# A change to a kernel

A Trainium2 kernel in Tile for eight cores. Each change is traced through the code before it is run; then its result is given, and at the end why.

## The inputs

From the reference program:

~~~python
kernel_name = 'mk_prb_d1_jaxref_r4_faa65b'
~~~

The reference program's inputs, by name, type and shape, before any split over the cores:

~~~text
L0_attn_x: bfloat16 [16, 512, 256]
L0_attn_Wq: bfloat16 [512, 256]
L0_attn_Wkv_down: bfloat16 [64, 256]
L0_attn_Wk_up: bfloat16 [512, 64]
L0_attn_Wv_up: bfloat16 [512, 64]
L0_attn_Wo: bfloat16 [256, 512]
L0_ffn_w_gate: bfloat16 [704, 256]
L0_ffn_w_up: bfloat16 [704, 256]
L0_ffn_w_down: bfloat16 [256, 704]
~~~

## The kernel

This version passes the check below.

~~~python
import concourse.bass as bass
from concourse import mybir
from concourse.kernels.custom_comms.mesh import tile_mesh_allgather_device
from concourse.libnrt import PhysicalAddress, get_dma_mask_from_physical, logical_to_physical_core_id
F32 = mybir.dt.float32
F16 = mybir.dt.float16
BF = mybir.dt.bfloat16
I32 = mybir.dt.int32
U16 = mybir.dt.uint16
A = mybir.AluOpType
AF = mybir.ActivationFunctionType
X = mybir.AxisListType.X
ALL = ("core_a", "core_b", "hbm")
GROUPS = [list(range(8))]
NT = 8
NH = 16
P1 = 3
ET = mybir.EngineType
MANUAL = {ET.SP}
NORM_ON_ACT = range(8)
def input_shard_spec():
    return {
        "L0_attn_x": (ALL, None, None),
        "L0_ffn_w_gate": (("core_a", "core_b"), "hbm"),
        "L0_ffn_w_up": (("core_a", "core_b"), "hbm"),
        "L0_ffn_w_down": (ALL, None),
    }
def gather_on_rank0(tc, cc, recv, out, mine):
    for arm in tc.SwitchCoreId([mybir.EngineType.Pool]):
        me = arm.logical % 8
        phys = [logical_to_physical_core_id(arm.logical - me + r, arm.node_id_4, trn_type="TRN2") for r in range(8)]
        masks = [get_dma_mask_from_physical(p, phys[0]) for p in phys]
        to = PhysicalAddress.from_phys(phys[0])
        cc.remote_dma(out[:, me], mine, remote_sem=recv, pid=to.pnc, routing_id=to.rid, dma_engine_mask=masks[me])
        if me == 0:
            cc.wait_inc(recv, sum(m.bit_count() for m in masks), acquire=[out])
def v16(ap):
    return ap.rearrange("p (b j) -> p b j", j=16)
def ajb(ap):
    return ap.rearrange("p (a j b) -> p a j b", a=4, j=16)
def bc(ap):
    return ap.rearrange("p (a b) -> p a b", a=4)[:, :, None, :].to_broadcast([128, 4, 16, 11])
MAGIC = 1.5 * 2.0**22
S14 = 2.0**14
def fp4_round(nc, y):
    yu = y.bitcast(U16)
    nc.vector.tensor_scalar(yu, yu, 255, None, A.add)
    nc.vector.tensor_scalar(yu, yu, 0xFE00, None, A.bitwise_and)
def fp4_exponent(nc, y, e):
    nc.vector.tensor_scalar(e.bitcast(I32), y.bitcast(I32), 0x7F800000, None, A.bitwise_and)
    nc.vector.tensor_scalar(e, e, 1.0, MAGIC, A.max, A.mult)
def fp4_grid(nc, y, e, y3, out, scale_bc):
    nc.gpsimd.tensor_tensor(y, y, e, A.add)
    nc.gpsimd.tensor_tensor(y, y, e, A.subtract)
    return nc.gpsimd.tensor_tensor(out, y3, scale_bc, A.mult)
def kernel(tc, ins, outs):
    nc = tc.nc
    out = outs[0]
    x = ins["L0_attn_x"]
    with (
        tc.sbuf_pool(name="const", bufs=1) as cp,
        tc.sbuf_pool(name="work", bufs=2) as wp,
        tc.sbuf_pool(name="pexp", bufs=3) as ep,
        tc.psum_pool(name="psA", bufs=2) as pA,
        tc.psum_pool(name="psB", bufs=3) as pB,
        tc.psum_pool(name="psC", bufs=3) as pC,
        tc.manual_schedule(engines=MANUAL),
    ):
        due, clock = [], [0]
        def later(n, f, *a):
            due.append((clock[0] + n, f, a))
        def tick():
            now = [d for d in due if d[0] <= clock[0]]
            due[:] = [d for d in due if d[0] > clock[0]]
            for _, f, a in now:
                f(*a)
            clock[0] += 1
        warm = cp.tile([128, 512], BF, name="warm")
        nc.vector.memset(warm[:], 0.0)
        neg = cp.tile([1, 512], F16, name="neg")
        nc.vector.memset(neg[:], -1.0)
        LT = [cp.tile([128, 1024], F16, name=f"LT{i}") for i in range(2)]
        QA = [cp.tile([128, 8, 512], F16, name=f"QA{i}") for i in range(2)]
        LR = [slice(0, 64), slice(64, 128)]
        ZR = [slice(64, 128), slice(0, 64)]
        OR = [slice(64, 65), slice(0, 1)]
        wz = warm[:].bitcast(F16)
        for i, eng in enumerate((nc.vector, nc.gpsimd)):
            eng.memset(LT[i][ZR[i], :], 0.0)
            eng.memset(QA[i][ZR[i], 0:1, :], 0.0)
        def neg_rows():
            for i in range(2):
                nc.sync.dma_start(
                    out=LT[i][OR[i], :].rearrange("p (a n) -> p a n", a=2),
                    in_=neg[:, None, :].to_broadcast([1, 2, 512]),
                )
        def zero_qa(g, n):
            for i in range(2):
                nc.sync.dma_start(out=QA[i][ZR[i], g : g + n, :], in_=wz[ZR[i], None, :].to_broadcast([64, n, 512]))
        xb = cp.tile([128, NT, 256], BF, name="xb")
        xf = x[:, :, :].rearrange("b (t p) d -> p (b t) d", p=128)
        nc.sync.dma_start(out=xb[:, 0:2, :], in_=xf[:, 0:2, :])
        nc.scalar.dma_start(out=xb[:, 2:4, :], in_=xf[:, 2:4, :])
        wkv = cp.tile([64, 256], BF, name="wkv")
        nc.scalar.dma_start(out=wkv[:], in_=ins["L0_attn_Wkv_down"][:, :])
        wk = cp.tile([128, 4, 64], BF, name="wk")
        nc.scalar.dma_start(out=wk[:], in_=ins["L0_attn_Wk_up"][:, :].rearrange("(k p) m -> p k m", p=128))
        wq = cp.tile([128, 4, 256], BF, name="wq")
        nc.scalar.dma_start(out=wq[:], in_=ins["L0_attn_Wq"][:, :].rearrange("(k p) m -> p k m", p=128))
        for i in range(2, 4):
            nc.sync.dma_start(out=xb[:, 2 * i : 2 * i + 2, :], in_=xf[:, 2 * i : 2 * i + 2, :])
        wgu = cp.tile([88, 4, 128], BF, name="wgu")
        nc.sync.dma_start(out=wgu[:, 0:2, :], in_=ins["L0_ffn_w_gate"][:, :].rearrange("(h p) c -> p h c", p=88))
        nc.sync.dma_start(out=wgu[:, 2:4, :], in_=ins["L0_ffn_w_up"][:, :].rearrange("(h p) c -> p h c", p=88))
        wd = cp.tile([32, 704], BF, name="wd")
        nc.sync.dma_start(out=wd[:], in_=ins["L0_ffn_w_down"][:, :])
        neg_rows()
        zero_qa(1, 3)
        wv = cp.tile([128, 4, 64], BF, name="wv")
        nc.sync.dma_start(out=wv[:], in_=ins["L0_attn_Wv_up"][:, :].rearrange("(k p) m -> p k m", p=128))
        wo = cp.tile([128, 2, 512], BF, name="wo")
        nc.sync.dma_start(out=wo[:], in_=ins["L0_attn_Wo"][:, :].rearrange("(k p) m -> p k m", p=128))
        zero_qa(4, 4)
        mhalf = cp.tile([128, 4], F32, name="mhalf")
        nc.vector.memset(mhalf[:], -0.5)
        idf = cp.tile([128, 128], F32, name="idf")
        nc.gpsimd.memset(idf[:], 0.0)
        nc.gpsimd.affine_select(
            out=idf[:], in_=idf[:], compare_op=A.not_equal, fill=1.0, base=0,
            pattern=[[-1, 128]], channel_multiplier=1,
        )
        idh = cp.tile([128, 128], F16, name="idh")
        idb = cp.tile([128, 128], BF, name="idb")
        dummy = cp.tile([128, 4], F32, name="dummy")
        nc.scalar.activation(dummy[:], mhalf[:], AF.Exp)
        Ln = cp.tile([128, NT, 65], F16, name="Ln")
        nc.gpsimd.memset(Ln[:, :, 64:65], 1.0)
        def warm_up(n):
            for _ in range(n):
                pwm = pB.tile([128, 512], F32, name="pwm", tag="B")
                nc.tensor.matmul(pwm[:], warm[:, 0:128], warm[:], start=True, stop=True)
        st = cp.tile([128, NT, 6], F32, name="st")
        mv = cp.tile([128, NT, 2], F32, name="mv")
        rstd = cp.tile([128, NT], F32, name="rstd")
        nmean = cp.tile([128, NT], F32, name="nmean")
        xn = cp.tile([128, NT, 256], F16, name="xn")
        xn32 = cp.tile([128, NT, 256], F32, name="xn32")
        xnT = cp.tile([128, 2, 1024], F16, name="xnT")
        def ln_stats(t0):
            for t in range(t0, t0 + 4):
                nc.vector.bn_stats(st[:, t, :], xb[:, t, :])
                if t > t0:
                    nc.vector.bn_aggr(mv[:, t - 1, :], st[:, t - 1, :])
            nc.vector.bn_aggr(mv[:, t0 + 3, :], st[:, t0 + 3, :])
        def ln_rstd(hb):
            sl = slice(4 * hb, 4 * hb + 4)
            nc.vector.tensor_scalar(rstd[:, sl], mv[:, sl, 1], 1e-5, None, A.add)
            nc.gpsimd.tensor_tensor(rstd[:, sl], rstd[:, sl], mhalf[:], A.pow)
        def ln_xn(t):
            if t >= 4:
                nc.scalar.activation(
                    xn[:, t, :], xb[:, t, :], AF.Identity, bias=nmean[:, t : t + 1], scale=rstd[:, t : t + 1]
                )
                return
            nc.vector.tensor_scalar(xn[:, t, :], xb[:, t, :], mv[:, t, 0:1], rstd[:, t : t + 1], A.subtract, A.mult)
        def ln_nmean(hb):
            sl = slice(4 * hb, 4 * hb + 4)
            nc.vector.scalar_tensor_tensor(nmean[:, sl], mv[:, sl, 0], -1.0, rstd[:, sl], A.mult, A.mult)
        def xn_transpose(hb):
            ts = range(4 * hb, 4 * hb + 4)
            for k in range(2):
                pt = pC.tile([128, 4, 128], F16, name="pt", tag="C")
                for t in ts:
                    nc.tensor.transpose(pt[:, t - 4 * hb, :], xn[:, t, k * 128 : k * 128 + 128], idh[:])
                nc.scalar.copy(xnT[:, k, hb * 512 : hb * 512 + 512], pt[:].rearrange("p a b -> p (a b)"))
        wkvT = cp.tile([128, 2, 128], F16, name="wkvT")
        Mw = cp.tile([128, 2, 4, 128], F16, name="Mw")
        def weights_qk():
            pw = pC.tile([128, 2, 64], BF, name="pw", tag="C")
            for k in range(2):
                nc.tensor.transpose(pw[:, k, :], wkv[:, k * 128 : k * 128 + 128], idb[0:64, 0:64])
            nc.scalar.copy(wkvT[:, :, 0:64], pw[:])
            nc.scalar.copy(wkvT[:, :, 64:128], pw[:])
            for par in range(2):
                pm = pA.tile([128, 2, 4, 64], F32, name="pm", tag="A")
                for mt in range(2):
                    for pr in range(4):
                        nc.tensor.matmul(
                            pm[:, mt, pr, :],
                            wq[64 * par : 64 * par + 64, pr, mt * 128 : mt * 128 + 128],
                            wk[64 * par : 64 * par + 64, pr, :],
                            start=True, stop=True,
                        )
                nc.scalar.mul(Mw[:, :, :, 64 * par : 64 * par + 64], pm[:], 0.125)
        def latents(b):
            tk = slice(b * 512, b * 512 + 512)
            pl = pC.tile([128, 512], F32, name="pl", tag="C")
            for k in range(2):
                nc.tensor.matmul(pl[:], wkvT[:, k, :], xnT[:, k, tk], start=(k == 0), stop=(k == 1))
            nc.vector.tensor_copy(LT[0][0:64, tk], pl[0:64, :])
            return lambda: nc.scalar.copy(LT[1][64:128, tk], pl[64:128, :])
        def latents_n(b):
            pn = pC.tile([128, 4, 64], F32, name="pn", tag="C")
            for t in range(4):
                for k in range(2):
                    nc.tensor.matmul(
                        pn[:, t, :], xnT[:, k, (4 * b + t) * 128 : (4 * b + t + 1) * 128], wkvT[:, k, 0:64],
                        start=(k == 0), stop=(k == 1),
                    )
            nc.scalar.copy(Ln[:, 4 * b : 4 * b + 4, 0:64], pn[:])
        def queries(g, between=None):
            b, pr = divmod(g, 4)
            pq = pC.tile([128, 512], F32, name="pq", tag="C")
            for k in range(2):
                nc.tensor.matmul(
                    pq[:], Mw[:, k, pr, :], xnT[:, k, b * 512 : b * 512 + 512], start=(k == 0), stop=(k == 1)
                )
            nc.scalar.copy(QA[0][0:64, g, :], pq[0:64, :])
            if between:
                between()
            nc.scalar.copy(QA[1][64:128, g, :], pq[64:128, :])
        wguq = cp.tile([88, 4, 128], F16, name="wguq")
        wdq = cp.tile([32, 704], F16, name="wdq")
        wsend = cp.tile([128, 544], F16, name="wsend")
        wall = cp.tile([128, 8, 544], F16, name="wall")
        nc.gpsimd.memset(wsend[64:128, 512:544], 0.0)
        wspec = {
            "gu": (88, 32, wgu[:].rearrange("p a b -> p (a b)")),
            "d": (32, 44, wd[:]),
        }
        wst = {}
        for tag, (P, NB, _) in wspec.items():
            F = NB * 16
            wst[tag] = [
                cp.tile([P, n], d, name=f"w{i}_{tag}") for i, (n, d) in enumerate(((NB, F32), (NB, F32), (F, F16)))
            ]
        def wq_scale(tag):
            P, NB, w = wspec[tag]
            nc.vector.tensor_reduce(wst[tag][0][:], v16(w), X, A.max, apply_absolute_value=True)
        def wq_inv(tag):
            P, NB, w = wspec[tag]
            am, iv, y = wst[tag]
            nc.vector.tensor_scalar(am[:], am[:], S14 / 6.0, 1e-12 * S14, A.mult, A.max)
            nc.vector.reciprocal(iv[:], am[:])
            nc.gpsimd.tensor_tensor(v16(y[:]), v16(w), iv[:, :, None].to_broadcast([P, NB, 16]), A.mult)
        def wq_round(tag):
            am, _, y = wst[tag]
            fp4_round(nc, y[:])
            if tag == "gu":
                nc.gpsimd.tensor_tensor(
                    v16(wguq[:].rearrange("p a b -> p (a b)")), v16(y[:]),
                    am[:, :, None].to_broadcast([88, 32, 16]), A.mult,
                )
            else:
                nc.vector.tensor_tensor(
                    wdq[:].rearrange("p (a j b) -> p a b j", a=4, j=16),
                    y[:].rearrange("p (a b j) -> p a b j", a=4, j=16),
                    am[:].rearrange("p (a b) -> p a b", a=4)[:, :, :, None].to_broadcast([32, 4, 11, 16]), A.mult,
                )
        def send_gu():
            pg = pC.tile([128, 4, 88], F16, name="pg", tag="C")
            for i in range(4):
                nc.tensor.transpose(pg[:, i, :], wguq[:, i, :], idh[0:88, 0:88])
            nc.vector.tensor_copy(
                wsend[:, 0:352].rearrange("p (m j b) -> p m j b", m=2, j=16),
                pg[:].rearrange("p a b -> p (a b)").rearrange("p (m b j) -> p m j b", m=2, j=16),
            )
        def send_d():
            pd = pC.tile([128, 6, 32], F16, name="pd", tag="C")
            for c in range(6):
                n = 128 if c < 5 else 64
                nc.tensor.transpose(pd[0:n, c, :], wdq[:, c * 128 : c * 128 + n], idh[0:32, 0:32])
            ds = wsend[:, 352:544].rearrange("p (c o) -> p c o", c=6)
            nc.vector.tensor_copy(ds[:, 0:5, :], pd[:, 0:5, :])
            nc.vector.tensor_copy(ds[0:64, 5, :], pd[0:64, 5, :])
            later(1, send_all)
        def send_all():
            tile_mesh_allgather_device(tc, wall[:], wsend[:], "R p f -> S p R f", replica_groups=GROUPS)
        wak = wall[:].rearrange("p (a k) n -> p a k n", k=2)
        def w_up(m, k, hf):
            return wak[:, 2 * hf : 2 * hf + 2, k, 176 * m : 176 * m + 176]
        def w_down(c):
            return wall[:, :, 352 + 32 * c : 384 + 32 * c]
        woT = cp.tile([128, 4, 256], BF, name="woT")
        BT = cp.tile([128, 4, 256], F16, name="BT")
        def weights_vo(step):
            if step == 0:
                pwo = pC.tile([128, 4, 256], BF, name="pwo", tag="C")
                for dt_ in range(4):
                    for ot in range(2):
                        nc.tensor.transpose(
                            pwo[:, dt_, ot * 128 : ot * 128 + 128], wo[:, ot, dt_ * 128 : dt_ * 128 + 128], idb[:]
                        )
                nc.scalar.copy(woT[:], pwo[:])
                return
            half = step - 1
            pb = pC.tile([128, 2, 256], F32, name="pb", tag="C")
            for par in range(2):
                ps = slice(64 * par, 64 * par + 64)
                for i in range(2):
                    pr = 2 * half + i
                    nc.tensor.matmul(pb[ps, i, :], wv[ps, pr, :], woT[ps, pr, :], start=True, stop=True)
            nc.scalar.copy(BT[:, 2 * half : 2 * half + 2, :], pb[:])
        xq = cp.tile([128, NT, 256], F16, name="xq")
        xqT = cp.tile([128, 2, 1024], F16, name="xqT")
        def normal_x(t2):
            for t in (t2, t2 + 1):
                nc.scalar.activation(
                    xn32[:, t, :], xb[:, t, :], AF.Identity, bias=nmean[:, t : t + 1], scale=rstd[:, t : t + 1]
                )
        quant_ops = {}
        fl = "p t (b j) -> p (t b) j"
        def quant_x(t2):
            d3 = xn32[:, t2 : t2 + 2, :].rearrange(fl, j=16)
            am = wp.tile([128, 32], F32, name="am_x", bufs=4)
            nc.vector.tensor_reduce(am[:], d3, X, A.max, apply_absolute_value=True)
            later(1, quant_x1, t2, d3, am)
        def quant_x1(t2, d3, am):
            nc.vector.tensor_scalar(am[:], am[:], 1.0 / 6.0, 1e-12, A.mult, A.max)
            later(1, quant_x2, t2, d3, am)
        def quant_x2(t2, d3, am):
            iv = wp.tile([128, 32], F32, name="iv_x", bufs=4)
            nc.vector.reciprocal(iv[:], am[:])
            y = wp.tile([128, 512], F32, name="y_x", bufs=3)
            nc.gpsimd.tensor_tensor(v16(y[:]), d3, iv[:, :, None].to_broadcast([128, 32, 16]), A.mult)
            later(3, quant_x3, t2, am, y)
        def quant_x3(t2, am, y):
            e = wp.tile([128, 512], F32, name="e_x")
            fp4_exponent(nc, y[:], e[:])
            quant_ops[t2] = fp4_grid(
                nc, y[:], e[:], v16(y[:]), xq[:, t2 : t2 + 2, :].rearrange(fl, j=16),
                am[:, :, None].to_broadcast([128, 32, 16]),
            )
            later(5, xq_transpose, t2)
        def xq_transpose(t2):
            px = pC.tile([128, 2, 2, 128], F16, name="px", tag="C")
            for i in range(2):
                for k in range(2):
                    nc.tensor.transpose(px[:, k, i, :], xq[:, t2 + i, k * 128 : k * 128 + 128], idh[:])
            nc.scalar.copy(xqT[:, :, t2 * 128 : t2 * 128 + 256], px[:].rearrange("p k t c -> p k (t c)"))
        On = cp.tile([128, NT, 512], F16, name="On")
        OT = cp.tile([128, 4, 1024], F16, name="OT")
        mcs, PTs, pos_ = {}, {}, {}
        def head(h):
            g, par = divmod(h, 2)
            return g, par, g // 4, g % 4
        def s_max(h, qt):
            g, par, b, pr = head(h)
            if par == 0 and qt == 0:
                mcs[g] = wp.tile([128, 2, 4], F16, name="mc", bufs=3)
            ps = pB.tile([128, 512], F32, name="ps", tag="B")
            nc.tensor.matmul(
                ps[:], QA[par][:, g, qt:512:4], LT[par][:, b * 512 : b * 512 + 512], start=True, stop=True
            )
            return g, par, qt, ps
        def s_max_reduce(g, par, qt, ps):
            nc.vector.tensor_reduce(mcs[g][:, par, qt : qt + 1], ps[:], X, A.max)
            if qt == 3:
                nc.sync.dma_start(out=QA[par][OR[par], g, :], in_=mcs[g][:, par, :])
        def scores(h, kt):
            g, par, b, pr = head(h)
            if kt == 0:
                PTs[h] = ep.tile([128, 4, 512], F16, name="PT")
            sT = pA.tile([128, 512], F32, name="sT", tag="A")
            ks = slice((4 * b + kt) * 128, (4 * b + kt) * 128 + 128)
            nc.tensor.matmul(sT[:], LT[par][:, ks], QA[par][:, g, :], start=True, stop=True)
            nc.scalar.activation(PTs[h][:, kt, :], sT[:], AF.Exp)
        def av(h, qt):
            g, par, b, pr = head(h)
            if qt == 0:
                pos_[h] = pC.tile([128, 4, 65], F32, name="po", tag="C")
            for kt in range(4):
                nc.tensor.matmul(
                    pos_[h][:, qt, :], PTs[h][:, kt, qt * 128 : qt * 128 + 128], Ln[:, 4 * b + kt, :],
                    start=(kt == 0), stop=(kt == 3),
                )
            if qt == 3:
                rl = wp.tile([128, 4], F32, name="rl", bufs=4)
                nc.vector.reciprocal(rl[:], pos_[h][:, :, 64])
                later(1, norm, h, rl)
        def norm(h, rl):
            g, par, b, pr = head(h)
            po = pos_[h]
            hh = 2 * pr + par
            if h in NORM_ON_ACT:
                for q in range(4):
                    nc.scalar.mul(On[:, 4 * b + q, hh * 64 : hh * 64 + 64], po[:, q, 0:64], rl[:, q : q + 1])
            else:
                nc.vector.tensor_tensor(
                    On[:, 4 * b : 4 * b + 4, hh * 64 : hh * 64 + 64], po[:, :, 0:64],
                    rl[:, :, None].to_broadcast([128, 4, 64]), A.mult,
                )
            if h % 2 == 1:
                later(2, o_transpose, h // 2)
        def o_transpose(g):
            b, pr = divmod(g, 4)
            pot = pC.tile([128, 4, 128], F16, name="pot", tag="C")
            for qt in range(4):
                nc.tensor.transpose(pot[:, qt, :], On[:, 4 * b + qt, pr * 128 : pr * 128 + 128], idh[:])
            nc.scalar.copy(OT[:, pr, b * 512 : b * 512 + 512], pot[:].rearrange("p a b -> p (a b)"))
        def scores2(s, i):
            qh, h = s // 4, 12 + s % 4
            g, par, b, pr = head(h)
            if i == 0:
                PTs[NH + s] = ep.tile([128, 4, 256], F16, name="PT2")
            pool, tag = (pA, "A") if s < 2 or i == 0 else (pB, "B")
            sT = pool.tile([128, 2, 256], F32, name="sT2", tag=tag)
            for k in range(2):
                ks = slice((4 + 2 * i + k) * 128, (4 + 2 * i + k) * 128 + 128)
                nc.tensor.matmul(
                    sT[:, k, :], LT[par][:, ks], QA[par][:, g, 256 * qh : 256 * qh + 256], start=True, stop=True
                )
            nc.scalar.activation(PTs[NH + s][:, 2 * i : 2 * i + 2, :], sT[:], AF.Exp)
        def av2(s, i):
            if i == 0:
                pos_[NH + s] = pC.tile([128, 2, 65], F32, name="po2", tag="C")
            po = pos_[NH + s]
            for kt in range(4):
                nc.tensor.matmul(
                    po[:, i, :], PTs[NH + s][:, kt, i * 128 : i * 128 + 128], Ln[:, 4 + kt, :],
                    start=(kt == 0), stop=(kt == 3),
                )
            if i == 1:
                rl = wp.tile([128, 2], F32, name="rl2", bufs=4)
                nc.vector.reciprocal(rl[:], po[:, :, 64])
                norm2(s, rl)
        def norm2(s, rl):
            qh, hh_ = s // 4, 4 + s % 4
            po = pos_[NH + s]
            t0 = 4 + 2 * qh
            if s < 0:
                for q in range(2):
                    nc.scalar.mul(On[:, t0 + q, hh_ * 64 : hh_ * 64 + 64], po[:, q, 0:64], rl[:, q : q + 1])
            else:
                nc.vector.tensor_tensor(
                    On[:, t0 : t0 + 2, hh_ * 64 : hh_ * 64 + 64], po[:, :, 0:64],
                    rl[:, :, None].to_broadcast([128, 2, 64]), A.mult,
                )
            if s % 2 == 1:
                later(1, o_transpose2, 2 + s % 4 // 2, qh)
        def o_transpose2(pr, qh):
            t0 = 4 + 2 * qh
            pot = pC.tile([128, 2, 128], F16, name="pot2", tag="C")
            for q in range(2):
                nc.tensor.transpose(pot[:, q, :], On[:, t0 + q, pr * 128 : pr * 128 + 128], idh[:])
            nc.scalar.copy(OT[:, pr, t0 * 128 : t0 * 128 + 256], pot[:].rearrange("p a b -> p (a b)"))
            if pr == 3:
                later(1, attn_out, 4, range(4))
                later(1, attn_out, 5, range(4))
                later(1, send_out, 2)
        def scores3(u):
            t, h = 6 + u // 4, 12 + u % 4
            g, par, b, pr = head(h)
            PTs[NH + 8 + u] = ep.tile([128, 4, 128], F16, name="PT3")
            sT = pA.tile([128, 4, 128], F32, name="sT3", tag="A")
            for kt in range(4):
                nc.tensor.matmul(
                    sT[:, kt, :], LT[par][:, (4 + kt) * 128 : (5 + kt) * 128],
                    QA[par][:, g, (t - 4) * 128 : (t - 3) * 128], start=True, stop=True,
                )
            nc.scalar.activation(PTs[NH + 8 + u][:], sT[:], AF.Exp)
            later(2, av3, u)
        def av3(u):
            po = pC.tile([128, 65], F32, name="po3", tag="C")
            for kt in range(4):
                nc.tensor.matmul(
                    po[:], PTs[NH + 8 + u][:, kt, :], Ln[:, 4 + kt, :], start=(kt == 0), stop=(kt == 3)
                )
            rl = wp.tile([128, 1], F32, name="rl3", bufs=4)
            nc.vector.reciprocal(rl[:], po[:, 64:65])
            t, hh_ = 6 + u // 4, 4 + u % 4
            nc.vector.tensor_scalar(On[:, t, hh_ * 64 : hh_ * 64 + 64], po[:, 0:64], rl[:], None, A.mult)
            if u % 2 == 1:
                later(1, o_transpose3, 2 + u % 4 // 2, t)
        def o_transpose3(pr, t):
            pot = pC.tile([128, 128], F16, name="pot3", tag="C")
            nc.tensor.transpose(pot[:], On[:, t, pr * 128 : pr * 128 + 128], idh[:])
            nc.scalar.copy(OT[:, pr, t * 128 : t * 128 + 128], pot[:])
            later(1, attn_out, t, range(pr, pr + 1))
            if pr == 3:
                later(1, send_out, t - 3)
        hh = cp.tile([128, NT, 704], F16, name="hh")
        mine = cp.tile([128, NT, 256], BF, name="mine")
        acc = cp.tile([128, 4, 256], F32, name="acc")
        hqT_s = {}
        hq_s = [cp.tile([128, 768], BF, name=f"hq{i}") for i in range(3)]
        for i in range(3):
            nc.gpsimd.memset(hq_s[i][:, 704:768], 0.0)
        def ffn_up(t, hf):
            pgu = []
            for m, pool, tag in ((0, pC, "C"), (1, pA, "A")):
                p2 = pool.tile([128, 2, 176], F32, name="p2" + tag, tag=tag)
                for k in range(2):
                    nc.tensor.matmul(
                        p2[:], xqT[:, k, t * 128 : t * 128 + 128], w_up(m, k, hf), start=(k == 0), stop=(k == 1)
                    )
                pgu.append(p2)
            sg = wp.tile([128, 2, 176], F32, name="sg", bufs=3)
            nc.scalar.activation(sg[:], pgu[0][:], AF.Silu)
            later(1, ffn_h, t, hf, sg, pgu)
        def ffn_h(t, hf, sg, pgu):
            nc.vector.scalar_tensor_tensor(
                hh[:, t, 352 * hf : 352 * hf + 352].rearrange("p (a n) -> p a n", a=2),
                sg[:], 2.0**-7, pgu[1][:], A.mult, A.mult,
            )
        def ffn_quant(t):
            hm = wp.tile([128, 44], F32, name="hm", bufs=5)
            nc.vector.tensor_reduce(
                hm[:], hh[:, t, :].rearrange("p (a j b) -> p a b j", a=4, j=16), X, A.max, apply_absolute_value=True
            )
            later(1, ffn_quant1, t, hm)
        def ffn_quant1(t, hm):
            nc.vector.tensor_scalar(hm[:], hm[:], 2.0**21 / 6.0, 1e-12 * 2.0**14, A.mult, A.max)
            hi = wp.tile([128, 44], F32, name="hi", bufs=4)
            nc.vector.reciprocal(hi[:], hm[:])
            later(1, ffn_quant2, t, hm, hi)
        def ffn_quant2(t, hm, hi):
            hi16 = wp.tile([128, 44], F16, name="hi16", bufs=4)
            nc.vector.tensor_scalar(hi16[:], hi[:], 128.0, 60000.0, A.mult, A.min)
            yh = wp.tile([128, 704], F16, name="yh", bufs=3)
            nc.gpsimd.tensor_tensor(ajb(yh[:]), ajb(hh[:, t, :]), bc(hi16[:]), A.mult)
            later(2, ffn_quant3, t, hm, yh)
        def ffn_quant3(t, hm, yh):
            fp4_round(nc, yh[:])
            nc.gpsimd.tensor_tensor(ajb(hq_s[t % 3][:, 0:704]), ajb(yh[:]), bc(hm[:]), A.mult)
        def hq_transpose(t):
            pht = pC.tile([128, 6, 128], BF, name="pht", tag="C")
            for c in range(6):
                nc.tensor.transpose(pht[:, c, :], hq_s[t % 3][:, c * 128 : c * 128 + 128], idb[:])
            hqT = wp.tile([128, 6, 128], BF, name="hqT", bufs=4)
            nc.scalar.copy(hqT[:], pht[:])
            hqT_s[t] = hqT
        def ffn_down(t, prs):
            hqT = hqT_s.pop(t)
            pf = pC.tile([128, 256], F32, name="pf", tag="C")
            nc.tensor.matmul(pf[:], idb[:], xb[:, t, :], start=True, stop=False)
            for pr in prs:
                nc.tensor.matmul(pf[:], OT[:, pr, t * 128 : t * 128 + 128], BT[:, pr, :], start=False, stop=False)
            pf3 = pf[:].rearrange("p (r o) -> p r o", r=8)
            for c in range(6):
                nc.tensor.matmul(pf3, hqT[:, c, :], w_down(c), start=False, stop=(c == 5))
            if len(prs) == 4:
                nc.scalar.copy(mine[:, t, :], pf[:])
            else:
                nc.scalar.copy(acc[:, t - 4, :], pf[:])
        pf2s = {}
        def attn_out(t, prs):
            if prs[0] == 0:
                pf2s[t] = pB.tile([128, 256], F32, name="pf2", tag="B")
            pf = pf2s[t]
            for pr in prs:
                nc.tensor.matmul(
                    pf[:], OT[:, pr, t * 128 : t * 128 + 128], BT[:, pr, :], start=(pr == 0), stop=(pr == 3)
                )
            if prs[-1] == 3:
                nc.vector.tensor_tensor(mine[:, t, :], pf[:], acc[:, t - 4, :], A.add)
        of = out[:, :, :].rearrange("(r b) (t p) d -> p r b t d", r=8, p=128)
        CH = ((0, 2), (2, 2), (4, 2), (6, 1), (7, 1))
        evs = {t0: cp.tile([128, 8, n, 256], BF, name=f"every{t0}") for t0, n in CH}
        def clear_out():
            with tc.issue_after(quant_ops[6].ins):
                for e in evs.values():
                    nc.gpsimd.memset(e[:].bitcast(F32), 0.0)
        def send_out(i):
            t0, n = CH[i]
            gather_on_rank0(tc, cc, cc.sems[i], evs[t0][:], mine[:, t0 : t0 + n, :])
            if t0 < 6:
                later(6 if t0 < 4 else 3, store_out, i)
            else:
                store_out(i)
        def store_out(i):
            t0, n = CH[i]
            for t in range(n):
                nc.sync.dma_start(out=of[:, :, t0 // 4, t0 % 4 + t, :], in_=evs[t0][:, :, t, :])
        maxes = [(h, qt) for h in range(NH) for qt in range(4)]
        pend = []
        def next_max(n=1):
            for _ in range(n):
                if maxes:
                    pend.append(s_max(*maxes.pop(0)))
        def reduce_max(n=2):
            for _ in range(n):
                if pend:
                    s_max_reduce(*pend.pop(0))
        warm_up(9)
        nc.vector.tensor_copy(idb[:], idf[:])
        nc.vector.tensor_copy(idh[:], idf[:])
        weights_qk()
        warm_up(3)
        ln_stats(0)
        ln_rstd(0)
        wq_scale("gu")
        for t in range(4):
            ln_xn(t)
        xn_transpose(0)
        ln_nmean(0)
        wq_scale("d")
        lt1 = latents(0)
        queries(0, lt1)
        wq_inv("gu")
        next_max(3)
        wq_inv("d")
        normal_x(0)
        reduce_max(1)
        wq_round("gu")
        queries(1)
        next_max(1)
        latents_n(0)
        reduce_max(1)
        next_max(1)
        quant_x(0)
        reduce_max(1)
        next_max(1)
        tick()
        reduce_max(1)
        next_max(1)
        ln_stats(4)
        ln_rstd(1)
        normal_x(2)
        tick()
        later(0, queries, 2)
        later(0, wq_round, "d")
        later(2, ln_nmean, 1)
        later(4, queries, 3)
        later(1, send_gu)
        later(2, send_d)
        for t in range(4, 8):
            later(5 + (t - 4) // 2, ln_xn, t)
        later(8, xn_transpose, 1)
        later(10, lambda: latents(1)())
        later(14, latents_n, 1)
        later(18, queries, 4)
        for n in range(1, 4):
            if n > 1:
                later((0, 0, 3, 6)[n], normal_x, 2 * n)
            later((2, 1, 4, 7)[n], quant_x, 2 * n)
        for h in range(P1):
            for i in range(4):
                scores(h, i)
                reduce_max()
                if i == 3:
                    for qt in range(4):
                        later(2 + qt, av, h, qt)
                tick()
                next_max()
        later(4, clear_out)
        for t in range(NT):
            for hf in range(2):
                ffn_up(t, hf)
                reduce_max()
                tick()
                if (2 * t + hf) % 2 == 0:
                    next_max()
        for n in range(1, 4):
            later((0, 1, 6, 11)[n], queries, 4 + n)
        for n in range(3):
            later((14, 16, 18)[n], weights_vo, n)
        with tc.collective(replica_groups=GROUPS, shared_outs=[e[:] for e in evs.values()], sems=len(CH)) as cc:
            for i in range(NT):
                t = (i + 4) % 8
                q = 4 * i + 1
                later(q, ffn_quant, t)
                later(q + 8, hq_transpose, t)
                d = q + 11
                later(d, ffn_down, t, range(4 if t < 4 else 0))
                if t in (1, 3):
                    later(d + 1, send_out, t // 2)
            n0 = 4 * (8 - P1)
            later(n0 + 26, attn_out, 6, range(2))
            later(n0 + 27, attn_out, 7, range(2))
            for h in range(P1, 12):
                for i in range(4):
                    scores(h, i)
                    reduce_max()
                    if i == 3:
                        for qt in range(4):
                            later(2 + qt, av, h, qt)
                    tick()
                    next_max()
            for s in range(4):
                for i in range(2):
                    scores2(s, i)
                    reduce_max()
                    if i == 1:
                        for q in range(2):
                            later(2 + q, av2, s, q)
                    tick()
                    next_max()
            for u in range(8):
                scores3(u)
                reduce_max()
                tick()
                next_max()
            while due:
                tick()
~~~

## The check

Each version is built for the chip and then run in the instruction-level simulator with its race detector on. The run must end, and the outputs must be finite and agree with the reference within bounds. A version can fail by a data race, a semaphore race, a deadlock, NaN or inf, wrong values, a read of memory that it has not written, or a refusal by the build. The simulator fills memory that was never written with NaN and refuses most reads of bytes that still belong to an earlier tile. Tile gives a tile its slot at its first write; tiles of one tag take their slots in the order in which the code first writes them, while other ready work may be reordered; a deadlock over slots is found when the kernel is built.

## Change 1, to the kernel above

~~~diff
--- before.py
+++ after.py
@@ -14,7 +14,7 @@
 GROUPS = [list(range(8))]
 NT = 8
 NH = 16
-P1 = 3
+P1 = 2
 ET = mybir.EngineType
 MANUAL = {ET.SP}
 NORM_ON_ACT = range(8)
@@ -592,15 +592,16 @@
         wq_scale("gu")
         for t in range(4):
             ln_xn(t)
+        ln_nmean(0)
         xn_transpose(0)
-        ln_nmean(0)
+        normal_x(0)
         wq_scale("d")
         lt1 = latents(0)
         queries(0, lt1)
         wq_inv("gu")
         next_max(3)
+        quant_x(0)
         wq_inv("d")
-        normal_x(0)
         reduce_max(1)
         wq_round("gu")
         queries(1)
@@ -608,7 +609,6 @@
         latents_n(0)
         reduce_max(1)
         next_max(1)
-        quant_x(0)
         reduce_max(1)
         next_max(1)
         tick()
@@ -643,7 +643,7 @@
                         later(2 + qt, av, h, qt)
                 tick()
                 next_max()
-        later(4, clear_out)
+        later(8, clear_out)
         for t in range(NT):
             for hf in range(2):
                 ffn_up(t, hf)
@@ -658,7 +658,7 @@
         with tc.collective(replica_groups=GROUPS, shared_outs=[e[:] for e in evs.values()], sems=len(CH)) as cc:
             for i in range(NT):
                 t = (i + 4) % 8
-                q = 4 * i + 1
+                q = 4 * i + (2 if i < 4 else 7)
                 later(q, ffn_quant, t)
                 later(q + 8, hq_transpose, t)
                 d = q + 11
~~~

### Trace

1. The diff, hunk by hunk.
 - `P1 = 3` becomes 2: heads before the FFN loop, `n0`, and the trip count of `for h in range(P1, 12)`.
 - `ln_nmean(0)` goes before `xn_transpose(0)`, and `normal_x(0)` moves up after it: `nmean`, `xn32`.
 - `quant_x(0)` moves up before `wq_inv("d")`: `am_x`, reading `xn32`.
 - Its old place and the old `normal_x(0)` place are removed.
 - `later(4, clear_out)` becomes `later(8, clear_out)`: the `evs` tiles and `quant_ops[6]`.
 - `q` becomes `4 * i + (2 if i < 4 else 7)`: the times of `ffn_quant`, `hq_transpose`, `ffn_down`, `send_out`.

2. Does the moved `normal_x(0)` read anything early? It reads `nmean[:, t : t + 1]` and `rstd` for t = 0, 1. `ln_rstd(0)` comes first, and `ln_nmean(0)` now writes `nmean[:, 0:4]` directly before `xn_transpose(0)`. `xb` comes from DMAs whose waits Tile generates. `quant_x(0)` then reads `xn32[:, 0:2, :]`, already written. These moves close.

3. Does `clear_out` find `quant_ops[6]`? Two `tick()` calls precede the head loop, so the clock is 2 there. `quant_x(6)` is due at 2 + 7 = 9, `quant_x1` at 10, `quant_x2` at 11, `quant_x3` at 14. The head loop now runs 2 × 4 = 8 ticks, at clocks 2 to 9, and leaves the clock at 10. `later(8, clear_out)` is due at 18, the same absolute clock as before (14 + 4). 18 > 14, so the key exists.

4. The FFN loop now starts at clock 10 instead of 14. Is every `xqT` slice written before `ffn_up(t, hf)` reads it? The chain after `quant_x` is +1, +1, +3, +5, so `xq_transpose` falls 10 clocks after `quant_x`.
 - t2 = 0: `quant_x(0)` runs at clock 0 whether or not it has moved, since no `tick()` lies between the old and new places. `quant_x1` is due at 1, `quant_x2` at 2, `quant_x3` at 5, `xq_transpose(0)` at 10.
 - t2 = 2: due at 3 + 10 = 13.
 - t2 = 4: 6 + 10 = 16.
 - t2 = 6: 9 + 10 = 19.
 The last head tick handles clock 9, with test `d[0] <= clock[0]`, so the entry due at 10 stays in `due`. The next code is `ffn_up(0, 0)`, before the loop's own `tick()`. It issues the matmuls with `xqT[:, k, t * 128 : t * 128 + 128]` at t = 0, columns 0 to 127. Only the following `tick()`, at clock 10, calls `xq_transpose(0)`, whose `nc.scalar.copy(xqT[:, :, t2 * 128 : ...` is the sole writer of columns 0 to 255. No memset touches `xqT`.

5. Could a dependency repair that order? Tile follows accesses in code order; the read comes first in the code, so the later copy is ordered after the read, not before it. In the old version the clock was 14 at this point and the transpose of clock 10 had been written. The first read of `xqT` therefore has no writer at all, and the tile has not even had its first write. This holds on every schedule.

6. Remaining tiles: `ffn_up(0, 1)` is at clock 11, after the copy. t = 2 reads at clock 14 (13 done), t = 4 at 18 (16 done), t = 6 at 22 (19 done). Only the first trip is early. Weights: `send_all` is at clock 5, so `wall` is written in time.

7. The later clocks. The collective begins at clock 26. `maxes` has issued 7 + 8 + 8 = 23 entries; index 32 goes out about clock 35, and `queries(4)` ran at 20. Indices 40, 48, 56 follow `queries(5)` to `queries(7)` at 27, 32, 37. Relative `ffn_down` times are 13, 17, 21, 25 for t = 4 to 7 and 34, 38, 42, 46 for t = 0 to 3. The latter need `BT`, done at 18, so they are late enough. Partial `attn_out` calls at 50 and 51 follow `acc` writes at 21 and 25. Nothing here fails by these counts.

8. Ranking: the read of `xqT` columns 0 to 127 before any write is certain and comes first. NaN through `Silu` into `hh` would only be its consequence. The forecast is a failure as a read of memory never written, at `ffn_up(0, 0)`.

Verdict before the run: it reads memory that it has not written, or goes out of bounds (chance of passing: 4 in 100).

### Result

The version read memory that it had not written, or went out of bounds.

~~~text
concourse.bass_interp.WorkerFailure: Worker process crashed during simulation: 1 (exit code 1), 2 (exit code 1), 3 (exit code 1), 4 (exit code 1), 5 (exit code 1), 6 (exit code 1), 8 (exit code 1)
Worker 1 raised RuntimeError: Attempt to read data for sbuf tensor xqT_188 (id: 48) accessed memory that's uninitialized
(The other workers' errors are in this exception's `raised`, and on stderr.)
~~~

## Trying a fix

Step 4 found this fault. Worker 1's uninitialized `xqT_188` is the `xqT` that `ffn_up(0, 0)` reads. `P1 = 2` takes four head ticks away, and the transpose due at 10 misses the last one, clock 9. Delay 4 for `t2 == 0` supplies the copy and keeps the shorter head loop.

~~~diff
--- before.py
+++ after.py
@@ -332,5 +332,5 @@
                 am[:, :, None].to_broadcast([128, 32, 16]),
             )
-            later(5, xq_transpose, t2)
+            later(5 if t2 else 4, xq_transpose, t2)
         def xq_transpose(t2):
             px = pC.tile([128, 2, 2, 128], F16, name="px", tag="C")
~~~

`quant_x3` for `t2 == 0` writes `xq` at clock 5, so the transpose and copy now run in the tick of clock 9, before `ffn_up(0, 0)`. The other pairs finish at 13, 16 and 19, before reads at 14, 18 and 22. At clock 9 only `po` of head 0 stays open in tag C, so `px` has a slot. `ffn_down(0)` at 60 follows the last needed `o_transpose` at 57. A hidden slot or ordering fault is the remaining risk. Chance of passing: 90 in 100.

The patched version passed the check.

The run confirms that the last head tick, at clock 9, is early enough for the first copy into `xqT`; the patched version was not run on a chip. The patch cures the fault and keeps every move of the change. It gives up one clock between `quant_x3` and `xq_transpose` for `t2 == 0`. A shorter delay at `later(3, quant_x3, t2, am, y)` for that pair would also fit by the clocks; it was not run.

## Why change 1 failed

The deciding rule comes from the code's own clock and from Tile's dependencies, which follow code order: a copy that stands later in the code than a read can only be held behind it. With `P1 = 3` the FFN loop was entered at clock 14, after the transpose due at 10.

The refusal is the simulator's. Without it, by the code, `ffn_up(0, 0)` would multiply whatever bytes lie in that tile's slot and give wrong FFN values for t = 0 (not run).

The trace in hindsight. Steps 4 and 5 decided it, and both hold: step 4 places the read before the tick that handles the transpose, and step 5 rules out that a dependency could turn the two round.

The doubts closed in steps 2, 3 and 7, and that over the weights in step 6, are supported by the patched version, which keeps those moves and changes only the transpose delay of the first pair. The later transposes of step 6 keep their clocks of 13, 16 and 19 there, ahead of the reads at 14, 18 and 22, so the pass supports them too.

To carry over. When a change shortens a loop that advances a software clock, recompute the due time of every delayed producer against the first read of what it writes that stands in code after that loop, and note whether the read comes before or after the tick of the same clock value.
